# A change to a kernel

A Trainium2 kernel in raw Bass. Each change is traced through the code before it is run; then its result is given, and at the end why.

## The inputs

From the reference program:

~~~python
kernel_name = 'mk_vit_tower_cls_d1_tok_img768_r4_b27b77'
~~~

The reference program's inputs, by name, type and shape:

~~~text
x: float32 [64, 3, 224, 224]
cls_tok: float32 [1, 1, 192]
L0_tok_W_proj: float32 [192, 768]
L0_tok_b_proj: float32 [192]
L0_attn_wq: float32 [4, 192, 192]
L0_attn_wk: float32 [4, 192, 192]
L0_attn_wv: float32 [4, 192, 192]
L0_attn_wo: float32 [4, 192, 192]
L0_attn_w_gate: float32 [192, 768]
L0_attn_w_up: float32 [192, 768]
L0_ffn_gate_w: float32 [192, 4]
L0_ffn_gate_b: float32 [4]
L0_ffn_gate_center: float32 [4]
L0_ffn_w1: float32 [4, 192, 768]
L0_ffn_b1: float32 [4, 768]
L0_ffn_w2: float32 [4, 768, 192]
L0_ffn_b2: float32 [4, 192]
~~~

## The kernel

This version passes the check below. Parts that the changes do not touch are left out, as marked.

~~~python
from contextlib import ExitStack
import concourse.bass as bass
from concourse import mybir
F32 = mybir.dt.float32
F16 = mybir.dt.float16
ALU = mybir.AluOpType
ACT = mybir.ActivationFunctionType
AX_X = mybir.AxisListType.X
IMGS = 64
PAIR = 2
STEPS = IMGS // PAIR
TOK = 197
TP = PAIR * TOK
D = 192
KB = 96
DB = D // KB
PATCH = 768
PKT = PATCH // 128
E = 4
HD = 16
G = E * D // KB
HG = KB // HD
HU = HG // 2
# ... lines 24 to 30 left out
QW = (0, 128)
KW0 = (0, TOK - 2 * 69)
KWN = (128, 138)
# ... lines 34 to 40 stand in the diff
LN_EPS = 1e-5
def tile_of(tt):
    half, img = tt // 2, tt % 2
    return half, img, TOK * img + 128 * half, ROWS[half]
def unit_of(u):
    return u // 8, u // 4 % 2, u // 2 % 2, u % 2
def twos_of(g):
    return [(0, 3, 3 * (g // 3), g % 3)] if g < 6 else [(0, 2, 6, g - 6), (2, 1, g, 2)]
def vit_layer(nc, x_t, wp, tok_bias, wqkv, wo, wgu, gate_w, gate_bc, w1, b1, w2, b2, ident, mask_id,
              masks, out):
    with ExitStack() as ctx:
        def sb(name, shape, dt=F32):
            return ctx.enter_context(nc.sbuf_tensor(name, shape, dt))
        def sem(name):
            return ctx.enter_context(nc.semaphore(name))
# ... lines 56 to 68 left out
        masks_s = sb("masks_s", [128, HU * sum(KWN)], F16)
        x_s = sb("x_s", [128, 2, PKT, TP], F16)
# ... lines 71 to 73 left out
        zt1 = sb("zt1", [128, 3, TP], F16)
        zt2 = sb("zt2", [128, 3, TP], F16)
# ... lines 76 to 80 left out
        qt_f, kt_f = sb("qt_f", [128, 2 * G * TP], F16), sb("kt_f", [128, 2 * G * TP], F16)
        stacks_f = sb("stacks_f", [128, (KS * HG + QS * HP) * TP], F16)
        v_f = sb("v_f", [128, PAIR * 3 * E * 12 * VW], F16)
        qt = qt_f[0:KB].rearrange("p (g s t) -> p g s t", s=2, g=G)
        kt = kt_f[0:KB].rearrange("p (g s t) -> p g s t", s=2, g=G)
        ot = qt_f[:].rearrange("p (e c t) -> p e c t", e=E, c=4)
        kst = stacks_f[:, 0:KS * HG * TP].rearrange("p (b h t) -> p b h t", b=KS, h=HG)
        qst = stacks_f[:, KS * HG * TP:].rearrange("p (b h t) -> p b h t", b=QS, h=HP)
        v = v_f[:].rearrange("p (i n h c) -> p i n h c", i=PAIR, n=3, h=E * 12)
        XR, PR = 3, 4
        p_s = sb("p_s", [128, XR * HU * KWN[1]])
        sig = p_s[:, 0:4 * D].rearrange("p (t d) -> p t d", t=4)
        smin = sb("smin", [128, XR, HU])
        pt_f = sb("pt_f", [128, PR * 2 * HU * KWN[1]], F16)
        pt = pt_f[:].rearrange("p (r s n) -> p r s n", r=PR, s=2)
# ... lines 96 to 99 left out
        lg = sb("lg", [128, 4, E])
        top = sb("top", [128, 4, 1])
        onehot = sb("onehot", [128, 4, E])
# ... lines 103 to 111 stand in the diff
        acc = sb("acc", [128, 4, D])
        bank = [ctx.enter_context(nc.psum_tensor(f"bank{n}", [128, 512], F32)) for n in range(8)]
        const_in = sem("const_in")
        stage_in = sem("stage_in")
        x_in = sem("x_in")
        y_out = sem("y_out")
        split_hi = sem("split_hi")
# ... lines 119 to 125 stand in the diff
        S = {n: sem(n) for n in names}
        nums = sorted(s.num for s in S.values())
        assert nums == list(range(nums[0], nums[0] + len(nums)))
# ... lines 129 to 134 left out
        wgu_raw = merge_b[:, 0:G * 2 * D].rearrange("p (g n) -> p g n", g=G)
# ... lines 136 to 157 left out
        def patch_psum(tt):
            return bank[PATCH_BANK][0:tile_of(tt)[3], D * (tt % 2):D * (tt % 2) + D]
# ... lines 160 to 171 left out
        def turn(pe, z, ready, b0, done):
            for tt in range(4):
                _, _, c0, rows = tile_of(tt)
                if ready:
                    pe.wait_ge(S[ready], tt + 1)
                for blk in range(2):
                    mm = nc.tensor.transpose(bank[b0 + blk][:, c0:c0 + rows],
                                             z[0:rows, tt, 128 * blk:128 * blk + 128], ident_s[0:rows, 0:rows])
            mm.then_inc(S[done], 1)
        def high_of(act, b0, target, done, his):
            act.wait_ge(S[done], 1)
            for blk in range(2):
                nc.scalar.copy(target[:, 2 * blk, :], bank[b0 + blk][:, 0:TP]).then_inc(S[his], 1)
        def low_of(dve, b0, target, his, los):
            dve.wait_ge(S[his], 1)
            nc.vector.tensor_tensor(target[:, 1, :], bank[b0][:, 0:TP], target[:, 0, :],
                                    ALU.subtract).then_inc(S[los], 1)
            dve.wait_ge(S[his], 2)
            nc.vector.tensor_tensor(target[64:128, 2, :], bank[b0 + 1][64:128, 0:TP], target[64:128, 2, :],
                                    ALU.subtract).then_inc(S[los], 1)
# ... lines 192 to 205 left out
        def inverse_std(pool, times):
            for half in range(2):
                t0, rows = 2 * half, ROWS[half]
                pool.wait_ge(S["var_ready"], 2 * times + half + 1)
                nc.gpsimd.tensor_tensor(rstd[0:rows, t0:t0 + 2], veps[0:rows, t0:t0 + 2],
                                        power[0:rows, t0:t0 + 2], ALU.pow).then_inc(S["rstd_ready"], 1)
# ... lines 212 to 231 left out
        def choose(dve, chain):
            dve.wait_ge(S["lg_mm"], 1)
            for half in range(2):
# ... lines 235 to 241 left out
                chain(nc.vector.tensor_tensor(lgh, lgh, gate_bc_s[0:rows, 1:2, :].broadcast_to(wide),
                                              ALU.subtract))
# ... lines 244 to 251 left out
        def turn_onehot(pe):
            pe.wait_ge(S["onehot_ready"], 2)
            for tt in range(4):
                _, _, c0, rows = tile_of(tt)
                mm = nc.tensor.transpose(bank[7][0:E, c0:c0 + rows], onehot[0:rows, tt, :],
                                         ident_s[0:rows, 0:rows])
            mm.then_inc(S["oht_mm"], 1)
        def copy_onehot(dve):
            dve.wait_ge(S["oht_mm"], 1)
            nc.vector.tensor_copy(oht[:], bank[7][0:E, 0:TP]).then_inc(S["oht_ready"], 1)
        def bias2(pe):
            pe.wait_ge(S["oht_ready"], 1)
            for tt in range(4):
                half, img, c0, rows = tile_of(tt)
                mm = product(bank[6 + half][0:rows, D * img:D * img + D],
# ... lines 267 to 269 left out
        def add_bias2(dve):
            for half in range(2):
                rows, t0 = ROWS[half], 2 * half
                dve.wait_ge(S["b2_mm"], half + 1)
                nc.vector.tensor_tensor(acc[0:rows, t0:t0 + 2, :], h[0:rows, t0:t0 + 2, :],
                                        bank[6 + half][0:rows, 0:2 * D].rearrange("p (t d) -> p t d", t=2),
                                        ALU.add).then_inc(S["acc_ready"], 1)
        HID_BANK, OUT_BANK, EARLY = 6, 4, 2
        def hidden_mm(pe, a):
# ... lines 279 to 281 left out
            product(bank[HID_BANK + a % 2][:, 0:TP],
                    [(w1_s[:, s, blk, e, 128 * m:128 * m + 128], zt2[:, zi, :]) for s, blk, zi in D_PASSES]
                    ).then_inc(S["hid_mm"], 1)
        def expert_mm(pe, b):
# ... lines 286 to 288 left out
            wait_low(pe, HM * e + HM - 2)
            pe.wait_ge(S["acc_ready"], 2 + max(b - 1, 0))
# ... lines 291 to 303 stand in the diff
                    for m in range(EARLY, HM):
                        hidden_mm(pe, HM * (e + 1) + m)
        def gelu(act, a):
            e, m = divmod(a, HM)
            act.wait_ge(S["hid_mm"], a + 1)
            if a >= GR:
                wait_low(act, a - GR)
            nc.scalar.activation(gel[:, a % GR, :], bank[HID_BANK + a % 2][:, 0:TP], ACT.Gelu,
                                 bias=b1_s[:, e, m:m + 1], scale=INV).then_inc(S["gel_ready"], 1)
        def hidden_high(eng, copy, a):
            e, m = divmod(a, HM)
            if m == 0 and e >= 1:
                eng.wait_ge(S["ffn_mm"], 4 * e)
            eng.wait_ge(S["gel_ready"], a + 1)
            copy(ht[:, 0, m, :], gel[:, a % GR, :]).then_inc(S["ht_hi"], 1)
        def experts_act(act):
            for a in range(HM * E):
                gelu(act, a)
                if a < HM:
                    hidden_high(act, nc.scalar.copy, a)
        def low_on_dve(a):
            return a >= HM and a % 2 == 1
        def wait_low(eng, a):
            done = S["ht_lo_dve" if low_on_dve(a) else "ht_lo"]
            eng.wait_ge(done, sum(low_on_dve(n) == low_on_dve(a) for n in range(a + 1)))
        def hidden_low(eng, tensor_tensor, a):
            eng.wait_ge(S["ht_hi"], a + 1)
            tensor_tensor(ht[:, 1, a % HM, :], gel[:, a % GR, :], ht[:, 0, a % HM, :], ALU.subtract
# ... lines 332 to 344 left out
        def add_expert(dve, b):
            e, tt = b // 4, b % 4
            rows = tile_of(tt)[3]
            dve.wait_ge(S["ffn_mm"], b + 1)
            dve.wait_ge(S["acc_ready"], 2 + b)
            nc.vector.scalar_tensor_tensor(out=acc[0:rows, tt, :], in0=bank[OUT_BANK + b % 2][0:rows, 0:D],
                                           scalar=onehot_inv[0:rows, tt, e:e + 1], in1=acc[0:rows, tt, :],
                                           op0=ALU.mult, op1=ALU.add).then_inc(S["acc_ready"], 1)
        def store(sp, pair):
            for tt in range(4):
                half, img, _, rows = tile_of(tt)
                sp.wait_ge(S["acc_ready"], 2 + 4 * (E - 1) + tt + 1)
                sp.dma_start(out[pair, img, 128 * half:128 * half + rows, :],
                             acc[0:rows, tt, :]).then_inc(y_out, 16)
        with nc.Block() as block:
            @block.sync
            def _(sp):
                sp.dma_start(x_raw, x_t[0]).then_inc(x_in, 16)
                consts = [(ident_s, ident), (mask_id_s, mask_id), (masks_s, masks),
                          (tok_bias_s, tok_bias), (b1_s, b1)]
                sp.dma_start(gate_bc_s[:], gate_bc).then_inc(y_out, 16)
                sp.dma_start(wo_raw, wo).then_inc(const_in, 16)
                sp.dma_start(wgu_raw, wgu).then_inc(const_in, 16)
                for n, (stage, c0, cols, rows, src, _, _, free) in enumerate(splits):
                    if free:
                        sp.wait_ge(split_lo, free)
                    sp.dma_start(stage[0:rows, c0:c0 + cols], src).then_inc(stage_in, 16)
                    sp.wait_ge(stage_in, 16 * (n + 1))
                for dst, src in consts:
                    sp.dma_start(dst[:], src).then_inc(const_in, 16)
                sp.wait_ge(const_in, 16 * (2 + len(consts)))
            @block.scalar
            def _(act):
# ... lines 378 to 385 left out
                act.wait_ge(x_in, 16)
                nc.scalar.copy(x_s[:, 0], x_raw).then_inc(split_hi, 1)
            @block.vector
            def _(dve):
                for n, (stage, c0, cols, rows, _, target, scale, _) in enumerate(splits):
                    dve.wait_ge(split_hi, n + 1)
                    nc.vector.scalar_tensor_tensor(out=target(1), in0=stage[0:rows, c0:c0 + cols],
                                                   scalar=scale, in1=target(0), op0=ALU.mult,
                                                   op1=ALU.subtract).then_inc(split_lo, 1)
                for g in range(2 * E):
                    dve.wait_ge(split_hi, len(splits) + g + 1)
                    nc.vector.scalar_tensor_tensor(out=wgu_s[:, 1, g, :], in0=bank[g][:, 0:2 * D],
                                                   scalar=WSCALE, in1=wgu_s[:, 0, g, :], op0=ALU.mult,
                                                   op1=ALU.subtract).then_inc(split_lo, 1)
                dve.wait_ge(split_hi, len(splits) + 2 * E + 1)
                nc.vector.tensor_tensor(x_s[:, 1], x_raw, x_s[:, 0], ALU.subtract).then_inc(split_lo, 1)
# ... lines 402 to 407 left out
            def _(pe):
                pe.wait_ge(const_in, 16 * 2)
                for g in range(2 * E):
                    e, i0 = g // 2, g % 2 * 128
                    for k in range(DB):
                        mm = nc.tensor.matmul(bank[g][:, 0:2 * D], wo_raw[:, k, e, i0:i0 + 128],
                                              wgu_raw[:, e * DB + k, :], start=(k == 0), stop=(k == DB - 1))
                    mm.then_inc(merge_mm, 1)
        with nc.Block() as block:
            @block.sync
            def _(sp):
                sp.dma_start(x_raw, x_t[1]).then_inc(x_in, 16)
            @block.tensor
            def _(pe):
                for n in range(4 * PATCH_PARTS):
                    patch_part(pe, n)
                turn(pe, z, "z1_ready", 4, "z1t_mm")
            @block.scalar
            def _(act):
                high_of(act, 4, zt1, "z1t_mm", "z1t_hi")
            @block.gpsimd
            def _(pool):
                inverse_std(pool, 0)
            @block.vector
            def _(dve):
# ... lines 433 to 438 left out
                    for img in range(PAIR):
                        moments(chain, h_next, 2 * half + img)
# ... lines 441 to 448 stand in the diff
        proj = qk[:6] + [("v", n) for n in range(8)] + qk[6:]
        v_first, PB = 6, 6
# ... lines 451 to 453 left out
        def proj_psum(n):
            kind, j = proj[n]
            if kind == "v":
                return bank[n % PB][0:ROWS[j // 4], 0:2 * D]
            return bank[n % PB][0:KB, 0:TP]
        def proj_target(n, part):
            kind, j = proj[n]
            if kind == "v":
                half, img, _, rows = tile_of(j // 2)
                return v[0:rows, img, 2 * half, 24 * (j % 2):24 * (j % 2) + 24, part * HD:part * HD + HD]
            return (kt if kind == "k" else qt)[:, j, part, :]
# ... lines 465 to 471 left out
        def stacks_done(g):
            return sum(16 * 9 * len(twos_of(n)) for n in range(g % 3, g + 1, 3))
        def queries_left(e):
            return [g for g in range(2 * e + 2, G)
                    if any(j0 <= j < j0 + n for _, n, j0, _ in twos_of(g) for j in (2 * e, 2 * e + 1))]
        SR, TR = 3, 3
        T_BANK, O_BANK, OT_BANK = SR, SR + TR, 7
        GU_BANKS = [u % SR for u in range(UNITS - SR, UNITS)] + [T_BANK] * (SR == 3)
        def o_bank(rows):
            return bank[O_BANK][0:rows, 0:PAIR * HG * VW].rearrange("p (i h c) -> p i h c", i=PAIR, h=HG)
        def p_slot(u):
            c0 = u % XR * HU * KWN[1]
            return p_s[0:ROWS[unit_of(u)[1]], c0:c0 + HU * KWN[unit_of(u)[1]]]
        def split_heads(ap):
# ... lines 486 to 501 stand in the diff
        def window_at(s, lag):
            u = s - lag
            return u // 4 if 0 <= u < UNITS and u % 4 == 3 else None
        def patch_at(s):
            n, half = s - PATCH_STEP, 2 * PATCH_PARTS
            if 0 <= n < half:
                return n
            return n - PATCH_GAP if half <= n - PATCH_GAP < 2 * half else None
        def turned_at(s):
            e, left = divmod(s - OT_STEP, 16)
            return (e, left // OT_GAP) if 0 <= e < E and left in (0, OT_GAP) else None
        with nc.Fori(0, STEPS) as i:
            with nc.Block(no_gpsimd_drain=True) as block:
                @block.sync
                def _(sp):
                    def stack_queries(g):
                        sp.wait_ge(S["proj_lo"], projected(g))
                        if g >= QS:
                            sp.wait_ge(S["scores_mm"], 8 * (g - QS + 1))
                        for two, n, j0, p in twos_of(g):
                            for b in range(3):
                                sp.dma_start(qst[32 * b:32 * b + 32, g % QS, two:two + n],
                                             qt[32 * p:32 * p + 32, j0:j0 + n, (0, 0, 1)[b]]
                                             ).then_inc(S[f"stacked{g % 3}"], 16)
                    def stack_keys(g):
                        sp.wait_ge(S["proj_lo"], projected(g))
                        if g >= KS:
                            sp.wait_ge(S["scores_mm"], 8 * (g - KS + 1))
                        for two, n, j0, p in twos_of(g):
                            for b in range(3):
                                for a in range(2):
                                    r0, k0, h0 = 32 * b + HD * a, 32 * p + HD * a, 2 * two + a
                                    sp.dma_start(kst[r0:r0 + HD, g % KS, h0:h0 + 2 * n - 1:2],
# ... lines 535 to 538 left out
                    for img in range(PAIR):
                        sp.wait_ge(S["proj_lo"], v_first + 2 * img + 2)
                        sp.dma_start(v[0:69, img, 1], v[KW0[1]:128, img, 0]).then_inc(S["v_dup"], 16)
                    stack_keys(1)
                    for g in range(1, G):
# ... lines 544 to 558 stand in the diff
                        if n == AT_BIAS2:
                            bias2(pe)
                        if n >= PB:
                            pe.wait_ge(S["proj_lo"], n - PB + 1)
                        if kind == "v":
# ... lines 564 to 567 left out
                        else:
                            m = 0 if kind == "q" else 1
                            passes = [(wqkv_s[:, s, m, blk, KB * j:KB * j + KB], zt1[:, zi, :])
                                      for s, blk, zi in D_PASSES]
                        product(proj_psum(n), passes).then_inc(S["proj_mm"], 1)
                    def scores(u):
                        g, half, hh, img = unit_of(u)
                        q0, rows = TOK * img + QW[half], ROWS[half]
                        k0, kn = TOK * img + KW0[half], KWN[half]
                        if u % 8 == 0:
                            pe.wait_ge(S[f"stacked{g % 3}"], stacks_done(g))
                        if u >= SR:
                            pe.wait_ge(S["p_ready"], u - SR + 1)
                        else:
                            pe.wait_ge(S["proj_lo"], last_use(u))
                        ps = bank[u % SR][0:rows, 0:HU * kn]
                        m0 = half * HU * KWN[0]
                        nc.tensor.matmul(ps, mask_id_s[:, 0:rows], masks_s[:, m0:m0 + HU * kn],
                                         start=True, stop=False)
                        for two, j0, j1 in ((0, 0, 2), (1, 2, 3)) if hh == 0 else ((1, 0, 1), (2, 1, 3)):
                            h0 = HU * hh
                            mm = nc.tensor.matmul(ps[:, j0 * kn:j1 * kn], qst[:, g % QS, two, q0:q0 + rows],
                                                  kst[:, g % KS, h0 + j0:h0 + j1, k0:k0 + kn],
                                                  start=False, stop=(j1 == HU))
                        mm.then_inc(S["scores_mm"], 1)
                    def turn_p(u):
                        _, half, _, _ = unit_of(u)
# ... lines 595 to 601 stand in the diff
                            mm = nc.tensor.transpose(bank[T_BANK + u % TR][0:nk, b * nk:b * nk + rows],
                                                     p_slot(u)[:, b * nk:b * nk + nk],
                                                     ident_s[0:rows, 0:rows])
                        mm.then_inc(S["pt_mm"], 1)
                    def times_v(u):
# ... lines 607 to 613 stand in the diff
                            pe.wait_ge(S["v_dup"], 32)
                        if u % 4 == 0 and w >= 1:
                            pe.wait_ge(S["o_copied"], w)
                        for j in range(HU):
                            head = HG * g + HU * hh + j
                            passes = []
                            for b in range(1 + half):
                                c = ((1 + half) * j + b) * nk
                                passes += [(pt[0:nk, u % PR, s, c:c + rows], v[0:nk, img, half + b, head, :])
                                           for s in range(2)]
                            mm = product(o_bank(rows)[:, img, HU * hh + j, :], passes)
                        mm.then_inc(S["pv_mm"], 1)
                    def turn_o(e, blk):
# ... lines 627 to 631 left out
                        for tt in range(4):
                            _, _, c0, rows = tile_of(tt)
                            mm = nc.tensor.transpose(bank[OT_BANK][:, c0:c0 + rows],
# ... lines 635 to 637 left out
                    def gate_up(tt, experts):
# ... lines 639 to 641 left out
                        for n in range(len(D_PASSES) * experts[0], len(D_PASSES) * (experts[-1] + 1)):
                            mm = nc.tensor.matmul(bank[GU_BANKS[tt]][0:rows, 0:2 * D], *passes[n],
                                                  start=(n == 0), stop=(n == len(passes) - 1))
                        return mm
                    for s in range(PIPE):
                        if s < UNITS:
                            scores(s)
                        n = patch_at(s)
                        if n is not None:
# ... lines 651 to 654 left out
                        if 0 <= s - LAG_T < UNITS:
                            turn_p(s - LAG_T)
                        if 0 <= s - LAG_PV < UNITS:
                            times_v(s - LAG_PV)
# ... lines 659 to 661 left out
                        if tt is not None:
                            if tt == 0:
                                pe.wait_ge(S["ot_lo"], 2 * (E - 1))
# ... lines 665 to 682 stand in the diff
                                             scale=proj_scale(n)).then_inc(S["proj_hi"], 1)
                        if n == PB:
                            act.wait_ge(x_in, 16 * i + 32)
                            nc.scalar.copy(x_s[:, 0], x_raw).then_inc(S["x_hi"], 1)
                    for s in range(PIPE):
                        u = s - LAG_HI
# ... lines 689 to 704 stand in the diff
                            if shift_on_dve(s):
                                act.wait_ge(S["shifted"], 1 + sum(shift_on_dve(j) for j in range(s)))
                                ins = nc.scalar.activation(p_slot(s), p_slot(s), ACT.Exp, scale=-1.0)
                            else:
                                act.wait_ge(S["min_ready"], s + 1)
                                if s >= XR:
                                    act.wait_ge(S["pt_mm"], s - XR + 1)
                                for j in range(HU):
                                    ins = nc.scalar.activation(
                                        p_slot(s)[:, j * kn:j * kn + kn], bank[s % SR][0:rows, j * kn:j * kn + kn],
                                        ACT.Exp, scale=-1.0, bias=smin[0:rows, s % XR, j:j + 1])
                            ins.then_inc(S["p_ready"], 1)
                        if turned_at(s - OT_HI):
                            e, blk = turned_at(s - OT_HI)
# ... lines 719 to 721 left out
                            nc.scalar.copy(ot[:, e, 2 * blk, :], bank[OT_BANK][:, 0:TP]
                                           ).then_inc(S["ot_hi"], 1)
                    high_of(act, OUT_BANK, zt1, "z1t_mm", "z1t_hi")
                    for tt in range(4):
                        rows = tile_of(tt)[3]
                        act.wait_ge(S["gu_mm"], tt + 1)
# ... lines 728 to 733 stand in the diff
                        half, g = w % 2, w // 2
                        e, gp, rows = g // 2, g % 2, ROWS[half]
                        o = o_e[0:rows, e % 2, 2 * half:2 * half + 2]
                        mine = o[:, :, KB * gp:KB * gp + KB].rearrange("p t (h d) -> p t h d", d=HD)
                        pool.wait_ge(S["o_copied"], w + 1)
                        if e >= 2 and gp == 0:
                            pool.wait_ge(S["ot_mm"], 2 * (e - 1))
                        nc.gpsimd.tensor_tensor(mine, o_raw[0:rows, w % 2, :, :, 0:HD],
                                                o_raw[0:rows, w % 2, :, :, HD:2 * HD],
                                                ALU.add).then_inc(S["o_summed"], 1)
                        pool.wait_ge(S["o_summed"], w + 1)
                        pool.wait_ge(S["o_rcp_ready"], w + 1)
                        rcp = o_rcp[0:rows, w % 2]
                        if gp == 1:
                            twice = o[:, :, D:256].rearrange("p t (h d) -> p t h d", d=HD)
                            nc.gpsimd.tensor_tensor(twice, mine[:, :, 2:HG], rcp[:, :, 2:HG].broadcast_to(
                                [rows, PAIR, HG - 2, HD]), ALU.mult).then_inc(S["o_twice"], 1)
                            pool.wait_ge(S["o_twice"], 2 * e + half + 1)
                        nc.gpsimd.tensor_tensor(mine, mine, rcp.broadcast_to([rows, PAIR, HG, HD]),
                                                ALU.mult).then_inc(S["o_ready"], 1)
                    pool.wait_ge(S["x_hi"], 1)
                    nc.gpsimd.tensor_tensor(x_s[:, 1], x_raw, x_s[:, 0], ALU.subtract).then_inc(S["x_lo"], 1)
# ... lines 756 to 775 stand in the diff
                        experts_pool(pool, e)
# ... lines 777 to 783 stand in the diff
                                                       scalar=proj_scale(n), in1=proj_target(n, 0),
                                                       op0=ALU.mult, op1=ALU.subtract).then_inc(S["proj_lo"], 1)
# ... lines 786 to 793 left out
                    for s in range(PIPE):
                        w = window_at(s, LAG_OC)
                        if w is not None:
                            rows = ROWS[w % 2]
                            dve.wait_ge(S["pv_mm"], 4 * w + 4)
# ... lines 799 to 801 left out
                        if s < UNITS:
                            half = unit_of(s)[1]
                            rows, kn = ROWS[half], KWN[half]
                            ps = split_heads(bank[s % SR][0:rows, 0:HU * kn])
                            least = smin[0:rows, s % XR, :]
                            dve.wait_ge(S["scores_mm"], s + 1)
                            nc.vector.tensor_reduce(least, ps, AX_X, ALU.min).then_inc(S["min_ready"], 1)
                            if shift_on_dve(s):
                                dve.wait_ge(S["min_ready"], s + 1)
                                if s >= XR:
                                    dve.wait_ge(S["pt_mm"], s - XR + 1)
                                nc.vector.tensor_tensor(split_heads(p_slot(s)), ps,
                                                        least.unsqueeze(2).broadcast_to([rows, HU, kn]),
                                                        ALU.subtract).then_inc(S["shifted"], 1)
                        u = s - LAG_LO
# ... lines 817 to 833 stand in the diff
                            dve.wait_ge(S["o_copied"], w + 1)
                            if w >= 2:
# ... lines 836 to 838 left out
                        n = patch_at(s - PATCH_LAG)
                        if n is not None and (n + 1) % (2 * PATCH_PARTS) == 0:
# ... lines 841 to 845 left out
                        if s == LN_STEPS[0]:
# ... lines 847 to 849 left out
                        if s == LN_STEPS[1]:
                            for tt in range(4):
                                normalise(dve, 0, h_next, z, "z1_ready", tt)
                        if turned_at(s - OT_LO):
                            e, blk = turned_at(s - OT_LO)
                            r0, third = ((0, 1), (64, 2))[blk]
                            dve.wait_ge(S["ot_hi"], 2 * e + blk + 1)
                            nc.vector.tensor_tensor(ot[r0:128, e, third, :], bank[OT_BANK][r0:128, 0:TP],
                                                    ot[r0:128, e, 2 * blk, :], ALU.subtract
                                                    ).then_inc(S["ot_lo"], 1)
                    low_of(dve, OUT_BANK, zt1, "z1t_hi", "z1t_lo")
                    for tt in range(4):
                        rows = tile_of(tt)[3]
                        sg, gu, gu_psum = sig[0:rows, tt, :], gated[0:rows, tt, :], bank[GU_BANKS[tt]]
# ... lines 864 to 868 left out
                        chain(nc.vector.scalar_tensor_tensor(out=gu, in0=gu_psum[0:rows, D:2 * D],
                                                             scalar=INV, in1=gu, op0=ALU.mult, op1=ALU.mult))
# ... lines 871 to 876 stand in the diff
                                normalise(dve, 1, h, z, "z2_ready", tt)
            nc.all_engine_barrier(sems_to_clear=per_turn)
        with nc.Block() as block:
            @block.sync
            def _(sp):
                store(sp, STEPS - 1)
# ... lines 883 to 898 stand in the diff
                for e in range(E):
# ... lines 900 to 906 stand in the diff
                add_bias2(dve)
                for e in range(E):
                    experts_dve(dve, e)
def layouts(x, cls_tok, L0_tok_W_proj, L0_tok_b_proj, L0_attn_wq, L0_attn_wk, L0_attn_wv, L0_attn_wo,
# ... lines 911 to 918 left out
    p = x.reshape(IMGS, 3, 14, 16, 14, 16).transpose(1, 3, 5, 0, 2, 4).reshape(PATCH, STEPS, PAIR, TOK - 1)
    x_t = np.zeros((STEPS, 128, PKT, PAIR, TOK), f)
    x_t[..., 1:] = p.reshape(PKT, 128, STEPS, PAIR, TOK - 1).transpose(2, 1, 0, 3, 4)
# ... lines 922 to 927 left out
    order = np.empty((G, HP), int)
    for g in range(G):
# ... lines 930 to 936 left out
    for half in range(2):
        q = QW[half] + np.arange(128)[:, None]
        k = KW0[half] + np.arange(KWN[half])[None, :]
        m = np.where((q - k >= 0) & (q - k < WIN), 0.0, MASKED)
        masks.append(np.tile(m, (1, HU)))
    c = np.ascontiguousarray
    return dict(
        x_t=x_t.reshape(STEPS, 128, PKT, TP),
# ... lines 945 to 971 left out
~~~

## The check

Each version is built for the chip and then run in the instruction-level simulator with its race detector on. The run must end, and the outputs must be finite and agree with the reference within bounds. A version can fail by a data race, a semaphore race, a deadlock, NaN or inf, wrong values, a read of memory that it has not written, or a refusal by the build. The simulator fills memory that was never written with NaN and refuses most reads of bytes that still belong to an earlier tile.

## Change 1, to the kernel above

~~~diff
--- before.py
+++ after.py
@@ -34,7 +34,6 @@
 UNITS = G * 8
 WSCALE = 256.0
 INV = 1.0 / WSCALE
-POOL_SPLITS = (0, 1, 2)
 DVE_SHIFTS = ()
 MASKED = 61440.0
 MASK_ID = 16384.0
@@ -103,9 +102,7 @@
         onehot_inv = sb("onehot_inv", [128, 4, E])
         oht = sb("oht", [E, TP], F16)
         GR = 3
-        gel_f = sb("gel_f", [128, GR * HU * KWN[1]])
-        gel = gel_f[:, 0:GR * TP].rearrange("p (r t) -> p r t", r=GR)
-        whole = gel_f[:].rearrange("p (r n) -> p r n", r=GR)
+        gel = sb("gel", [128, GR, TP])
         ht_f = sb("ht_f", [128, 2 * HM * TP], F16)
         ht = ht_f[:].rearrange("p (s m t) -> p s m t", s=2, m=HM)
         x_raw = ht_f[:].bitcast(F32).rearrange("p (k t) -> p k t", k=PKT)
@@ -119,7 +116,7 @@
         split_lo = sem("split_lo")
         merge_mm = sem("merge_mm")
         names = """patch_mm embedded z1_ready z2_ready z1t_mm z1t_hi z1t_lo z2t_mm z2t_hi z2t_lo var_ready rstd_ready
-            proj_mm proj_hi proj_lo v_dup stacked0 stacked1 stacked2 scores_mm min_ready shifted p_ready pt_mm pt_hi pt_lo pt_whole pt_hi_dve pt_lo_pool pv_mm
+            proj_mm proj_hi proj_lo v_dup stacked0 stacked1 stacked2 scores_mm min_ready shifted p_ready pt_mm pt_hi pt_lo pv_mm
             o_copied o_summed o_rcp_ready o_twice o_ready ot_mm ot_hi ot_lo gu_mm sig_ready dve_own h_moved
             lg_mm onehot_ready oht_mm oht_ready b2_mm acc_ready hid_mm gel_ready ht_hi ht_lo ht_lo_dve ffn_mm
             x_hi x_lo""".split()
@@ -291,13 +288,15 @@
             product(bank[OUT_BANK + b % 2][0:rows, 0:D], [(ht[:, s, m, c0:c0 + rows], w2_s[:, w, e, m, :])
                                                           for m in range(HM) for s, w in ((0, 0), (0, 1), (1, 0))]
                     ).then_inc(S["ffn_mm"], 1)
-        def experts_pe(pe):
+        def experts_pe(pe, turn_tokens):
             for m in range(HM):
                 hidden_mm(pe, m)
             for e in range(E):
                 if e + 1 < E:
                     for m in range(EARLY):
                         hidden_mm(pe, HM * (e + 1) + m)
+                if e == E - 1 and turn_tokens:
+                    turn(pe, z, "z2_ready", 0, "z2t_mm")
                 for tt in range(4):
                     expert_mm(pe, 4 * e + tt)
                 if e + 1 < E:
@@ -441,8 +440,7 @@
                 for tt in range(4):
                     normalise(dve, 0, h_next, z, "z1_ready", tt)
                 low_of(dve, 4, zt1, "z1t_hi", "z1t_lo")
-                dve.wait_ge(S["z1t_mm"], 1)
-                nc.vector.memset(z[:], 0.0)
+                nc.vector.memset(zt2[:], 0.0)
                 nc.vector.memset(h[:], 0.0)
         nc.all_engine_barrier(sems_to_clear=per_turn)
         qk = [(kind, j) for j in range(G) for kind in ("k", "q")]
@@ -486,16 +484,10 @@
             return ap.rearrange("p (h k) -> p h k", h=HU)
         def shift_on_dve(u):
             return u % 4 in DVE_SHIFTS
-        def split_on_pool(u):
-            return u % 4 in POOL_SPLITS
-        def count(kind, u):
-            return sum(kind(n) == kind(u) for n in range(u + 1))
-        def wait_turned_read(eng, u):
-            eng.wait_ge(S["pt_whole" if split_on_pool(u) else "pt_lo"], count(split_on_pool, u))
-        LAG_T, LAG_HI, LAG_LO, LAG_PV = 2, 3, 4, 6
-        LAG_OC, LAG_OR = 7, 8
-        OT_STEP, OT_GAP, OT_HI, OT_LO = 26, 3, 1, 2
-        PATCH_STEP, PATCH_GAP, PATCH_LAG = 1, 1, 1
+        LAG_T, LAG_HI, LAG_LO, LAG_PV = 2, 3, 4, 5
+        LAG_OC, LAG_OR = 6, 7
+        OT_STEP, OT_GAP, OT_HI, OT_LO = 25, 3, 1, 2
+        PATCH_STEP, PATCH_GAP, PATCH_LAG = 0, 1, 1
         GU_STEPS = {66: 0, 69: 1, 70: 2, 74: 3}
         LN_STEPS = (68, 70)
         PIPE = 16 * (E - 1) + OT_STEP + OT_GAP + OT_LO + 1
@@ -544,15 +536,11 @@
                         stack_queries(g)
                         if g + 1 < G:
                             stack_keys(g + 1)
-                    sp.wait_ge(S["ffn_mm"], 4 * E)
-                    sp.dma_start(x_raw, x_t[(i + 2) % STEPS]).then_inc(x_in, 16)
                     store(sp, (i + (STEPS - 1)) % STEPS)
                 @block.tensor
                 def _(pe):
-                    turn(pe, z, None, 6, "z2t_mm")
                     for n, (kind, j) in enumerate(proj):
                         if n == AT_LOGITS:
-                            pe.wait_ge(S["z2t_lo"], 2)
                             logits()
                         if n == AT_ONEHOT:
                             turn_onehot(pe)
@@ -595,7 +583,7 @@
                         rows, kn, nk = ROWS[half], KWN[half], (128, 69)[half]
                         pe.wait_ge(S["p_ready"], u + 1)
                         if u >= TR:
-                            wait_turned_read(pe, u - TR)
+                            pe.wait_ge(S["pt_lo"], u - TR + 1)
                         else:
                             pe.wait_ge(S["proj_lo"], last_use(T_BANK + u))
                         for b in range(HU * kn // nk):
@@ -607,7 +595,7 @@
                         g, half, hh, img = unit_of(u)
                         w = u // 4
                         rows, nk = ROWS[half], (128, 69)[half]
-                        pe.wait_ge(S["pt_lo_pool" if split_on_pool(u) else "pt_lo"], count(split_on_pool, u))
+                        pe.wait_ge(S["pt_lo"], u + 1)
                         if u == 0:
                             pe.wait_ge(S["acc_ready"], 2)
                         if u == 4:
@@ -665,18 +653,16 @@
                             if tt < SR:
                                 pe.wait_ge(S["p_ready"], UNITS - SR + tt + 1)
                             else:
-                                for u in range(UNITS - TR, UNITS):
-                                    wait_turned_read(pe, u)
+                                pe.wait_ge(S["pt_lo"], UNITS)
                             gate_up(tt, range(0, E - 1))
                     turn(pe, z, "z1_ready", OUT_BANK, "z1t_mm")
                     pe.wait_ge(S["ot_lo"], 2 * E)
                     for tt in range(4):
                         gate_up(tt, range(E - 1, E)).then_inc(S["gu_mm"], 1)
                     pe.wait_ge(S["z1t_lo"], 2)
-                    experts_pe(pe)
+                    experts_pe(pe, True)
                 @block.scalar
                 def _(act):
-                    high_of(act, 6, zt2, "z2t_mm", "z2t_hi")
                     for n in range(len(proj)):
                         act.wait_ge(S["proj_mm"], n + 1)
                         nc.scalar.activation(proj_target(n, 0), proj_src(n), ACT.Copy,
@@ -689,16 +675,11 @@
                         if 0 <= u < UNITS:
                             half = unit_of(u)[1]
                             nk, n = (128, 69)[half], HU * KWN[half]
-                            turned = bank[T_BANK + u % TR][0:nk, 0:n]
                             act.wait_ge(S["pt_mm"], u + 1)
-                            if split_on_pool(u):
-                                if u >= GR and split_on_pool(u - GR):
-                                    act.wait_ge(S["pt_lo_pool"], count(split_on_pool, u - GR))
-                                nc.scalar.copy(whole[0:nk, u % GR, 0:n], turned).then_inc(S["pt_whole"], 1)
-                            else:
-                                if u >= PR:
-                                    act.wait_ge(S["pv_mm"], u - PR + 1)
-                                nc.scalar.copy(pt[0:nk, u % PR, 0, 0:n], turned).then_inc(S["pt_hi"], 1)
+                            if u >= PR:
+                                act.wait_ge(S["pv_mm"], u - PR + 1)
+                            nc.scalar.copy(pt[0:nk, u % PR, 0, 0:n], bank[T_BANK + u % TR][0:nk, 0:n]
+                                           ).then_inc(S["pt_hi"], 1)
                         if s < UNITS:
                             half = unit_of(s)[1]
                             rows, kn = ROWS[half], KWN[half]
@@ -728,6 +709,9 @@
                         nc.scalar.activation(sig[0:rows, tt, :], bank[GU_BANKS[tt]][0:rows, 0:D], ACT.Exp,
                                              scale=-INV).then_inc(S["sig_ready"], 1)
                     experts_act(act)
+                    high_of(act, 0, zt2, "z2t_mm", "z2t_hi")
+                    act.wait_ge(S["ffn_mm"], 4 * E)
+                    act.dma_start(x_raw, x_t[(i + 2) % STEPS]).then_inc(x_in, 16)
                 @block.gpsimd
                 def _(pool):
                     def divide(w):
@@ -756,20 +740,11 @@
                     pool.wait_ge(S["acc_ready"], 2)
                     nc.gpsimd.tensor_copy(h[:, 0:2], h_next[:, 0:2])
                     nc.gpsimd.tensor_copy(h[0:ROWS[1], 2:4], h_next[0:ROWS[1], 2:4]).then_inc(S["h_moved"], 1)
-                    for s in range(PIPE):
-                        u = s - LAG_LO
-                        if 0 <= u < UNITS and split_on_pool(u):
-                            half = unit_of(u)[1]
-                            nk, n = (128, 69)[half], HU * KWN[half]
-                            pool.wait_ge(S["pt_hi_dve"], count(split_on_pool, u))
-                            nc.gpsimd.tensor_tensor(pt[0:nk, u % PR, 1, 0:n], whole[0:nk, u % GR, 0:n],
-                                                    pt[0:nk, u % PR, 0, 0:n], ALU.subtract
-                                                    ).then_inc(S["pt_lo_pool"], 1)
-                        w = window_at(s, LAG_OR)
-                        if w is not None:
-                            divide(w)
-                        if s == LN_STEPS[1]:
-                            inverse_std(pool, 0)
+                    for w in range(2 * G - 2):
+                        divide(w)
+                    inverse_std(pool, 0)
+                    divide(2 * G - 2)
+                    divide(2 * G - 1)
                     experts_pool(pool, 0)
                     inverse_std(pool, 1)
                     for e in range(1, E):
@@ -777,7 +752,6 @@
                 @block.vector
                 def _(dve):
                     chain = Chain(dve)
-                    low_of(dve, 6, zt2, "z2t_hi", "z2t_lo")
                     for n in range(len(proj)):
                         dve.wait_ge(S["proj_hi"], n + 1)
                         nc.vector.scalar_tensor_tensor(out=proj_target(n, 1), in0=proj_src(n),
@@ -817,17 +791,10 @@
                         if 0 <= u < UNITS:
                             half = unit_of(u)[1]
                             nk, n = (128, 69)[half], HU * KWN[half]
-                            hi = pt[0:nk, u % PR, 0, 0:n]
-                            if split_on_pool(u):
-                                dve.wait_ge(S["pt_whole"], count(split_on_pool, u))
-                                if u >= PR:
-                                    dve.wait_ge(S["pv_mm"], u - PR + 1)
-                                nc.vector.tensor_copy(hi, whole[0:nk, u % GR, 0:n]).then_inc(S["pt_hi_dve"], 1)
-                            else:
-                                dve.wait_ge(S["pt_hi"], count(split_on_pool, u))
-                                nc.vector.tensor_tensor(pt[0:nk, u % PR, 1, 0:n],
-                                                        bank[T_BANK + u % TR][0:nk, 0:n], hi, ALU.subtract
-                                                        ).then_inc(S["pt_lo"], 1)
+                            dve.wait_ge(S["pt_hi"], u + 1)
+                            nc.vector.tensor_tensor(pt[0:nk, u % PR, 1, 0:n], bank[T_BANK + u % TR][0:nk, 0:n],
+                                                    pt[0:nk, u % PR, 0, 0:n], ALU.subtract
+                                                    ).then_inc(S["pt_lo"], 1)
                         w = window_at(s, LAG_OR)
                         if w is not None:
                             rows = ROWS[w % 2]
@@ -871,6 +838,8 @@
                         chain(nc.vector.tensor_tensor(h[0:rows, tt, :], h[0:rows, tt, :], gu, ALU.add))
                         moments(chain, h, tt)
                     for e in range(E):
+                        if e == E - 1:
+                            low_of(dve, 0, zt2, "z2t_hi", "z2t_lo")
                         experts_dve(dve, e)
                         if e == 0:
                             for tt in range(4):
@@ -883,16 +852,14 @@
                 sp.wait_ge(y_out, 64 * STEPS + 80)
             @block.tensor
             def _(pe):
-                turn(pe, z, None, 6, "z2t_mm")
-                pe.wait_ge(S["z2t_lo"], 2)
                 logits()
                 turn_onehot(pe)
                 bias2(pe)
                 pe.wait_ge(S["acc_ready"], 2)
-                experts_pe(pe)
+                experts_pe(pe, False)
             @block.scalar
             def _(act):
-                high_of(act, 6, zt2, "z2t_mm", "z2t_hi")
+                act.wait_ge(x_in, 16 * (STEPS + 2))
                 experts_act(act)
             @block.gpsimd
             def _(pool):
@@ -900,7 +867,6 @@
                     experts_pool(pool, e)
             @block.vector
             def _(dve):
-                low_of(dve, 6, zt2, "z2t_hi", "z2t_lo")
                 choose(dve, Chain(dve))
                 copy_onehot(dve)
                 dve.wait_ge(y_out, 64 * STEPS + 16)
~~~

### Trace

1. Hunks in order.
- Constants, `gel`, names: POOL_SPLITS, `whole` and three semaphores go; `gel` becomes [128, 3, TP].
- `experts_pe`: optional turn of `z` into banks 0 and 1 before the last expert.
- First pipeline block: `zt2` is zeroed instead of `z`, and the wait on `z1t_mm` goes.
- Lags: PV 5, OC 6, OR 7, OT_STEP 25, PATCH_STEP 0.
- SP loses the load of `x_raw`; PE, ACT and DVE lose the turn at the head of the loop.
- `pt` splitting: ACT makes every high part and DVE every low part.
- ACT tail: `high_of` on bank 0, then the `x_raw` DMA.
- Pool: straight `divide` calls around `inverse_std`.
- DVE tail: `low_of` before `experts_dve` of the last expert.
- Epilogue: no turn; ACT waits on `x_in`.

2. Names and space. G = 4·192/96 = 8, UNITS = 64. `gel[:, a % GR, :]` keeps its shape, and no printed line still uses `whole` or the removed semaphores. SBUF shrinks. All operands of the new high copy (ACT reads PSUM, writes fp16 SBUF) and subtraction (DVE, one PSUM input) are legal.

3. First contents of `zt2`. Is it read before a write? The first `logits()` and `hidden_mm` read the zeros of `nc.vector.memset(zt2[:], 0.0)`, with an all-engine barrier between. `z` needs no zero: its next reader waits for `z1_ready`, and the late turn waits `z2_ready` to tt + 1. The removed `z1t_mm` wait protected only the memset of `z`. This closes.

4. Banks 0 and 1 at the late turn. GU_BANKS is 61 % 3, 62 % 3, 63 % 3, then 3, that is 1, 2, 0, 3. ACT reads them for `sig_ready` and DVE for `gated`. DVE emits `z2_ready` after the gate work, so the fourth value implies those reads have ended. Experts use banks 4 to 7. The next projections reuse 0 and 1 after the barrier. No collision is found.

5. Overwriting `zt2` at the tail. Its last readers are the 24 hidden products (HM = 6, because the `ht_f` view as F32 has PKT = 6 blocks). At e = 2 the PE issues a = 18 and 19, four expert products, then 20 to 23. The turn comes at e = 3, behind all of them. The Trainium skill states that matmuls start and complete in program order, so `z2t_mm` = 1 follows every read. ACT writes after that, and DVE subtracts after `z2t_hi` 1 and 2. Ordered.

6. Can the late `low_of` block a cycle? DVE waits `z2t_hi`, produced after `experts_act`. `gelu(act, 22)` calls `wait_low(act, 19)`, and 19 is odd and at least HM, so DVE must supply `ht_lo_dve` for a = 19. If `experts_dve(dve, 3)` supplies that low part itself, DVE waits for ACT and ACT for DVE. If `experts_dve(dve, 2)` supplies it ahead, the cycle is absent: 22 and 23 proceed, then `high_of`. The body of `experts_dve` stands among lines 332 to 344, left out. The printed lines allow both readings, so this stays open.

7. The rest of that tail, given a = 19 available. `gelu` 23 waits for low 20, on Pool. The `hidden_high` for a = 18 waits `ffn_mm` 12, and PE finishes expert 2 before hidden 20. PE's turn needs only `z2_ready`, produced after expert 0. ACT copies before waiting `ffn_mm` 16, so the last expert is not held up by ACT's DMA wait. No second cycle.

8. Attention pipeline. First trip: `turn_p(0)` is at s = 2, ACT high at 3, DVE low at 4, `times_v(0)` at 5. Middle, u = 20: ACT at s = 23 waits `pv_mm` 17, issued by PE at s = 21. PE `turn_p(20)` at 22 waits `pt_lo` 18, made by DVE at 21. Window w = 5: `times_v(20)` at s = 25 waits `o_copied` 5; DVE copies w = 4 at s = 25 before its other work, and needs `pv_mm` 20, issued at 24. Last: u = 63 has high at 66, low at 67, PV at 68; `gate_up(3)` at 74 waits `pt_lo` 64. The counts are single-kind, so u + 1 is exact.

9. Buffer reuse. `pt` has four slots; the high write waits for PV of u − 4. The low write waits `pt_hi` u + 1, hence also the old PV. The transpose bank is reused after `pt_lo` u − 2, and DVE's low itself follows ACT's read of the bank. ACT and DVE therefore do not read one transpose bank at once.

10. Pool order. DVE reaches step 68 before making `var_ready`. Pool reaches `inverse_std` after `divide(13)`. DVE's reciprocals: w = 14 at s = 66, w = 15 at s = 70, before `normalise` there. The copy of w = 15 is at s = 69 and can need only slot w = 13 released, already summed. `divide(14)` and `divide(15)` then finish ahead of `turn_o` for e = 3 at s = 73. No cycle in the printed lines; lines 799 to 801 and 836 to 838 are left out.

11. Patch steps. PATCH_STEP and OT_STEP both fall by one, so the last patch part keeps its distance to the first `turn_o`. The bank's guard is in left-out lines; only the schedule position shifts.

12. The `x_raw` DMA on ACT. It overwrites `ht` after `ffn_mm` 16, when every expert product has read `ht` and each product waited for its low parts. Iteration i waits 16·i + 32: i = 0 gives the two loads before the loop, i = 1 gives 48, including the load from i = 0. Only one such DMA is in flight when a wait is met. After 32 iterations the total is 16·34, exactly `16 * (STEPS + 2)`, so the epilogue's first `ht` write waits for landed data. Later Pool and DVE `ht` writes follow `ht_hi`. This closes.

13. Epilogue. `zt2` from the last loop is ready behind the barrier; `experts_pe(pe, False)` avoids waiting for a `z2_ready` that nobody makes there. DVE no longer waits `z2t_hi`, in step with ACT. Removed producers and consumers match.

14. Weighing. The riskiest new access that closes is the DMA into `x_raw`, closed by `act.wait_ge(x_in, 16 * (STEPS + 2))` and the `ffn_mm` wait. The one remaining exposure is the DVE/ACT cycle of step 6, a certain deadlock if the low parts of expert 3 lie in its own `experts_dve` call. The printed lines prove no fault, and the moved waits, counts and buffers agree throughout, so a pass is forecast with that reservation.

Verdict before the run: it passes the check (chance of passing: 66 in 100).

### Result

The version passed the check.

## Why change 1 passed

A near version failed with a data race:

~~~text
RaceCondition: Single-core race (core 0)
WRITE(ht_f) without proper synchronization with prior op WRITE(ht_f) that updates x_in to 544, but this WRITE only waited on x_in >= 528. The prior op is SDMA packets on HWDGE queue of Activation (qActDynamicHW) engines 0,1,2,3,4,5,6,7,8,9,10,11,12,13,14,15 (#31 on engine 0).
[cut]
~~~

From that version to this one (the hunks that bear on the fault; 18 others are left out):

~~~diff
--- before.py
+++ after.py
@@ -727,4 +710,5 @@
                                              scale=-INV).then_inc(S["sig_ready"], 1)
                     experts_act(act)
+                    high_of(act, 0, zt2, "z2t_mm", "z2t_hi")
                     act.wait_ge(S["ffn_mm"], 4 * E)
                     act.dma_start(x_raw, x_t[(i + 2) % STEPS]).then_inc(x_in, 16)
@@ -884,14 +853,12 @@
             @block.tensor
             def _(pe):
-                turn(pe, z, None, 6, "z2t_mm")
-                pe.wait_ge(S["z2t_lo"], 2)
                 logits()
                 turn_onehot(pe)
                 bias2(pe)
                 pe.wait_ge(S["acc_ready"], 2)
-                experts_pe(pe)
+                experts_pe(pe, False)
             @block.scalar
             def _(act):
-                high_of(act, 6, zt2, "z2t_mm", "z2t_hi")
+                act.wait_ge(x_in, 16 * (STEPS + 2))
                 experts_act(act)
             @block.gpsimd
~~~

`x_raw` is a view of `ht_f`, so the load issued at the end of each loop turn and the first high part of the epilogue write the same bytes. The change puts that load on the ACT queue, `act.dma_start(x_raw, x_t[(i + 2) % STEPS])`. What keeps it right is the epilogue's `act.wait_ge(x_in, 16 * (STEPS + 2))`, ahead of `experts_act(act)`.

With STEPS = 32, two loads before the loop and 32 in it give 16 · 34 = 544. The last turn's own wait is 16 · 31 + 32 = 528. The near version also loads from ACT but starts its epilogue with `high_of(act, 6, ...)` and no wait on `x_in`; the message reports exactly that, 544 against 528, and the queue of Activation. The writer is likely ACT's first copy in `hidden_high`. The rule comes from the message and, for the chip, from the Trainium skill: only the full completion count shows that the data has landed.

The kernel before the change has no such wait either. There SP issued the load before the stores, and DVE waits for `y_out` at 64 * STEPS + 16 before `add_bias2`, on which the experts depend; that order likely covered the load.

The trace in hindsight. Step 12 decided it: its 16·34 equals the 544 in the near version's message, and it names the epilogue wait that holds back the first `ht` write. Steps 6, 10 and 11 rested partly on left-out lines, and step 7 took the producer of even low parts to be Pool without a printed line. The pass settles, in the simulator, step 6's open doubt: DVE's `low_of` before `experts_dve(dve, 3)` does not close a cycle with `gelu` 22, so the low part for a = 19 is likely supplied in an earlier call. It likewise leaves no deadlock in step 10's window order and no patch-bank conflict from step 11.

To carry over. When a DMA load moves to another issuing queue, check that every first write to the aliased bytes, in the epilogue too, waits for the full count of that load's semaphore or is ordered behind the load by another wait; recount the loads before and inside the loop.
